# A change to a kernel

A Trainium2 kernel in Tile for eight cores. Each change is traced through the code before it is run; then its result is given, and at the end why.

## The inputs

From the reference program:

~~~python
kernel_name = 'mk_xattn_ffn_d1_seqx_r4_2b3bef'
~~~

The reference program's inputs, by name, type and shape, before any split over the cores:

~~~text
x: bfloat16 [8, 512, 512]
ctx_2048: bfloat16 [8, 1601, 512]
L0_xattn_wq: bfloat16 [512, 512]
L0_xattn_bq: bfloat16 [512]
L0_xattn_wkv: bfloat16 [1024, 512]
L0_xattn_bkv: bfloat16 [1024]
L0_xattn_wp: bfloat16 [512, 512]
L0_xattn_bp: bfloat16 [512]
L0_ffn_w_gate: bfloat16 [512, 8]
L0_ffn_wi_0: bfloat16 [8, 512, 256]
L0_ffn_wi_1: bfloat16 [8, 512, 256]
L0_ffn_wo: bfloat16 [8, 256, 512]
~~~

## The kernel

This version passes the check below.

~~~python
import contextlib
from collections import deque
import ml_dtypes
import numpy as np
from concourse import bass, mybir
from concourse.kernels.custom_comms.mesh import tile_mesh_allgather_device
F32 = mybir.dt.float32
BF16 = mybir.dt.bfloat16
I32 = mybir.dt.int32
U32 = mybir.dt.uint32
ACT = mybir.ActivationFunctionType
ALU = mybir.AluOpType
AX = mybir.AxisListType
ENG = mybir.EngineType
CORES = ("core_a", "core_b", "hbm")
P = 128
T = 512
D = 512
KD = D // P
M = 1601
NK = 13
MP = NK * P
H = 16
DH = 32
E = 8
FM = 256
EPS = 1e-5
MAGIC = 12582912.0
SCALE = 1.0 / float(np.sqrt(DH))
CHUNKS = ((0, 2), (2, 1), (3, 1))
DEN_LO, DEN_HI = 1e-30, 1e30
def input_shard_spec():
    return {"x": (CORES, None, None), "ctx_2048": (CORES, None, None)}
def kernel(tc, ins, outs):
    body(tc, ins, outs)
def body(tc, ins, outs):
    nc = tc.nc
    x, ctx, out = ins["x"], ins["ctx_2048"], outs[0]
    ident_dram = nc.inline_tensor(np.eye(P).astype(ml_dtypes.bfloat16))
    iota_dram = nc.inline_tensor(np.tile(np.arange(E, dtype=np.float32), (P, 1)))
    with contextlib.ExitStack() as st:
        cst = st.enter_context(tc.sbuf_pool(name="cst", bufs=1))
        wrk = st.enter_context(tc.sbuf_pool(name="wrk", bufs=2))
        pp = st.enter_context(tc.sbuf_pool(name="pp", bufs=6))
        ps = st.enter_context(tc.psum_pool(name="ps", bufs=1))
        pairs = [ps.tile([P, 2, 512], F32, name=f"pair{i}") for i in range(2)]
        singles = [ps.tile([P, 512], F32, name=f"single{i}") for i in range(4)]
        early_cm = tc.sbuf_pool(name="early", bufs=1)
        early = early_cm.__enter__()
        xs = cst.tile([P, 4, D], BF16, name="xs")
        wq = early.tile([P, 4, D], BF16, name="wq")
        wkv = ins["L0_xattn_wkv"]
        wkT = [early.tile([P, KD, P], BF16, name="wkT0"), early.tile([P, KD, 3 * P], BF16, name="wkTr")]
        wvT = early.tile([P, KD, D], BF16, name="wvT")
        cx = [early.tile([P, KD, 512], BF16, name="cxa"), early.tile([P, KD, 512], BF16, name="cxb"),
              early.tile([P, KD, 640], BF16, name="cxc")]
        ident = cst.tile([P, P], BF16, name="ident")
        iota8 = cst.tile([P, E], F32, name="iota8")
        bqt = cst.tile([P, 4], BF16, name="bqt")
        bkt = cst.tile([P, 4], BF16, name="bkt")
        bv = cst.tile([P, D], BF16, name="bv")
        bp = cst.tile([P, D], BF16, name="bp")
        wp = early.tile([P, 4, D], BF16, name="wp")
        wg = cst.tile([P, KD, E], BF16, name="wg")
        wi0 = cst.tile([P, E, KD, FM], BF16, name="wi0")
        wi1 = cst.tile([P, E, KD, FM], BF16, name="wi1")
        wo = cst.tile([P, E, 2, D], BF16, name="wo")
        xr = x[0].rearrange("(t p) d -> p t d", p=P)
        wqr = ins["L0_xattn_wq"].rearrange("(t p) d -> p t d", p=P)
        ld = nc.sync.dma_start
        ldT = nc.sync.dma_start_transpose
        ld(xs[:, 0:2, :], xr[:, 0:2, :])
        ldT(wkT[0][:], wkv[0:P, :])
        ld(wq[:, 0, :], wqr[:, 0, :])
        ldT(cx[0][:], ctx[0, 0:512, :])
        ld(bkt[:], ins["L0_xattn_bkv"][0:D].rearrange("(t p) -> p t", p=P))
        ld(ident[:], ident_dram[:])
        ldT(wvT[:], wkv[D:2 * D, :])
        ld(bqt[:], ins["L0_xattn_bq"].rearrange("(t p) -> p t", p=P))
        ld(bv[:], ins["L0_xattn_bkv"][D:2 * D].unsqueeze(0).broadcast_to([P, D]))
        ldT(cx[1][:], ctx[0, 512:1024, :])
        ld(cx[2][:, :, 576:577], ctx[0, 1600:1601, :].rearrange("o (k p) -> p k o", p=P))
        ldT(cx[2][:, :, 0:576], ctx[0, 1024:1600, :])
        ldT(wkT[1][:], wkv[P:D, :])
        ld(xs[:, 2:4, :], xr[:, 2:4, :])
        ld(wq[:, 1:4, :], wqr[:, 1:4, :])
        ld(wp[:], ins["L0_xattn_wp"].rearrange("(t p) d -> p t d", p=P))
        ld(iota8[:], iota_dram[:])
        ld(bp[:], ins["L0_xattn_bp"][:].unsqueeze(0).broadcast_to([P, D]))
        ld(wg[:], ins["L0_ffn_w_gate"].rearrange("(t p) e -> p t e", p=P))
        for e0 in (0, 4):
            ld(wi0[:, e0:e0 + 4], ins["L0_ffn_wi_0"][e0:e0 + 4].rearrange("e (k p) m -> p e k m", p=P))
            ld(wi1[:, e0:e0 + 4], ins["L0_ffn_wi_1"][e0:e0 + 4].rearrange("e (k p) m -> p e k m", p=P))
        for e0 in (0, 4):
            ld(wo[:, e0:e0 + 4], ins["L0_ffn_wo"][e0:e0 + 4].rearrange("e (k p) d -> p e k d", p=P))
        KT = [cst.tile([P, MP], BF16, name=f"KT{g}") for g in range(4)]
        QT = [cst.tile([P, T], BF16, name=f"QT{g}") for g in range(4)]
        V = [cst.tile([P, H, 34], BF16, name=f"V{j}") for j in range(NK)]
        ones = cst.tile([P, P], BF16, name="ones")
        recs = cst.tile([P, 4, H], F32, name="recs")
        oam = cst.tile([P, 4, 4], F32, name="oam")
        for g in range(4):
            nc.gpsimd.memset(KT[g][:, M:MP], 0.0)
        nc.gpsimd.memset(V[12][:], 0.0)
        for j in range(NK):
            nc.gpsimd.memset(V[j][:(P if j < 12 else 65), :, 32:33], 1.0)
        nc.gpsimd.memset(ones[:], 1.0)
        def scales(am, n=1):
            s = wrk.tile([P, n], F32, name=f"qs{n}")
            nc.vector.tensor_scalar(s[:], am, 1.0 / 127.0, 1e-8, op0=ALU.mult, op1=ALU.max)
            r = wrk.tile([P, n], F32, name=f"qr{n}")
            nc.vector.reciprocal(r[:], s[:])
            return s, r
        def absmax(dst, src):
            nc.vector.tensor_reduce(dst, src, axis=AX.X, op=ALU.max, apply_absolute_value=True)
        def quant(src, dst, s, r, eng=None):
            eng = eng or nc.vector
            rq = wrk.tile([P, D], F32, name="rq")
            eng.tensor_scalar(rq[:], src, r, MAGIC, op0=ALU.mult, op1=ALU.add)
            eng.tensor_scalar(dst, rq[:], MAGIC, s, op0=ALU.subtract, op1=ALU.mult)
        def qdq(src, dst):
            am = wrk.tile([P, 1], F32, name="am")
            absmax(am[:], src)
            s, r = scales(am[:])
            quant(src, dst, s[:], r[:])
        def rstd_of(dst, var, n=1):
            v = wrk.tile([P, 2, n], F32, name=f"nv{n}")
            nc.vector.tensor_scalar(v[:, 0, :], var, EPS, None, op0=ALU.add)
            nc.vector.tensor_scalar(v[:, 1, :], var, EPS, 0.25, op0=ALU.add, op1=ALU.mult)
            yi = wrk.tile([P, 2, n], I32, name=f"nyi{n}")
            nc.vector.tensor_scalar(yi[:, 1, :], v[:, 0, :].bitcast(I32), -0.5, float(0x5F3759DF), op0=ALU.mult, op1=ALU.add)
            y = yi[:, 1, :].bitcast(F32)
            a = wrk.tile([P, 6, n], F32, name=f"na{n}")
            nc.vector.tensor_tensor(a[:, 4, :], y, y, op=ALU.mult)
            nc.vector.tensor_tensor(a[:, 0, :], a[:, 4, :], v[:, 0, :], op=ALU.mult)
            nc.vector.scalar_tensor_tensor(a[:, 1, :], a[:, 0, :], -3.0, y, op0=ALU.add, op1=ALU.mult)
            nc.vector.tensor_tensor(a[:, 5, :], a[:, 1, :], a[:, 1, :], op=ALU.mult)
            nc.vector.tensor_tensor(a[:, 2, :], a[:, 5, :], v[:, 1, :], op=ALU.mult)
            nc.vector.scalar_tensor_tensor(a[:, 3, :], a[:, 2, :], -3.0, a[:, 1, :], op0=ALU.add, op1=ALU.mult)
            nc.vector.tensor_scalar(dst, a[:, 3, :], 0.25, None, op0=ALU.mult)
        pst = {"av": 0, "held": None, "clock": 0}
        used = {}
        def take(n):
            pst["clock"] += 1
            used[n] = pst["clock"]
            return n
        def lru():
            cand = [n for n in range(4) if n != pst["av"] and n != pst["held"]]
            return min(cand, key=lambda n: used.get(n, 0))
        def bank(kind="any", hold=False):
            n = take(lru())
            if hold:
                pst["held"] = n
            return singles[n][:]
        def next_av():
            n = lru()
            take(pst["av"])
            pst["av"] = n
            return singles[n][:, 0:264].rearrange("p (q h c) -> p q h c", q=2, h=4)
        def transpose4(src, b):
            v = b[:, 0:256].bitcast(BF16).rearrange("p (k c) -> p k c", k=4)
            for k in range(4):
                nc.tensor.transpose(v[:, k, :], src[:, k * P:(k + 1) * P], ident[:])
            return v
        def put_T(src, dst, kind, act=False):
            v = transpose4(src, bank(kind))
            if act:
                nc.scalar.copy(dst, v)
            else:
                nc.any.tensor_copy(dst, v)
        xT = early.tile([P, KD, T], BF16, name="xT")
        wqT = early.tile([P, KD, D], BF16, name="wqT")
        wpT = cst.tile([P, KD, D], BF16, name="wpT")
        xq = early.tile([P, 4, D], BF16, name="xq")
        wqq = early.tile([P, 4, D], BF16, name="wqq")
        wpq = early.tile([P, 4, D], BF16, name="wpq")
        def qproj(g, q0, q1, kind):
            pq = bank(kind)
            for k in range(KD):
                nc.tensor.matmul(pq[:, 0:q1 - q0], wqT[:, k, g * P:(g + 1) * P], xT[:, k, q0:q1], start=(k == 0), stop=(k == KD - 1))
            nc.vector.tensor_scalar(QT[g][:, q0:q1], pq[:, 0:q1 - q0], bqt[:, g:g + 1], None, op0=ALU.add)
        def kproj(g, b, kind, act=False):
            n = 512 if b < 3 else 65
            src = cx[b][:, :, 0:512] if b < 3 else cx[2][:, :, 512:577]
            w = wkT[0] if g == 0 else wkT[1][:, :, (g - 1) * P:g * P]
            pk = bank(kind)
            for k in range(KD):
                nc.tensor.matmul(pk[:, 0:n], w[:, k, :], src[:, k, :], start=(k == 0), stop=(k == KD - 1))
            dst = KT[g][:, b * 512:b * 512 + n]
            if act:
                nc.scalar.activation(dst, pk[:, 0:n], ACT.Identity, bias=bktf[:, g:g + 1])
            else:
                nc.vector.tensor_scalar(dst, pk[:, 0:n], bktf[:, g:g + 1], None, op0=ALU.add)
        def vproj(j, kind, evac=True):
            n = P if j < 12 else 65
            pc = min(j // 4, 2)
            c0 = (j - 4 * pc) * P
            pv = bank(kind)
            for k in range(KD):
                nc.tensor.matmul(pv[:n, :], cx[pc][:, k, c0:c0 + n], wvT[:, k, :], start=(k == 0), stop=(k == KD - 1))
            def finish():
                if evac:
                    nc.any.tensor_copy(V[j][:n, :, 0:32], pv[:n, :].rearrange("p (h d) -> p h d", h=H))
                else:
                    nc.scalar.copy(V[j][:n, :, 0:32], pv[:n, :].rearrange("p (h d) -> p h d", h=H))
            if not evac:
                return finish
            finish()
        fill_q = deque()
        def add(cost, fn, deadline=None, notbefore=-1):
            fill_q.append((cost, fn, deadline, notbefore))
        def fill(i, budget, spent, kind):
            while fill_q:
                cost, fn, dl, nb = fill_q[0]
                must = any(d is not None and d <= i for _, _, d, _ in fill_q)
                if not must and (spent >= budget or nb > i):
                    break
                fill_q.popleft()
                fn(kind)
                spent += cost
            return spent
        def drain():
            while fill_q:
                fill_q.popleft()[1]("any")
        def qk(b, hps):
            c, steps = b
            t0, QTL = CHUNKS[c]
            CQ, q0 = QTL * P, t0 * P
            for s, (g, j) in enumerate(steps):
                for hp in hps:
                    for h in range(2):
                        r = (hp * 2 + h) * 32
                        nc.tensor.matmul(pairs[hp][:, h, s * CQ:(s + 1) * CQ],
                                         KT[g][r:r + 32, j * P:(j + 1) * P], QT[g][r:r + 32, q0:q0 + CQ],
                                         start=True, stop=True)
            pts = []
            for hp in hps:
                pt = pp.tile([P, 2, 512], BF16, name="pt")
                nc.scalar.activation(pt[:], pairs[hp][:], ACT.Exp, scale=SCALE)
                pts.append(pt)
            return pts
        av = {}
        def avs(b, pts):
            c, steps = b
            t0, QTL = CHUNKS[c]
            CQ = QTL * P
            o = os_[c]
            for s, (g, j) in enumerate(steps):
                if j == 0:
                    av["t"] = next_av()
                a = av["t"]
                for hh in range(4):
                    for qt in range(QTL):
                        nc.tensor.matmul(a[:, qt, hh, :], pts[hh // 2][:, hh % 2, s * CQ + qt * P:s * CQ + (qt + 1) * P],
                                         V[j][:, g * 4 + hh, 0:33], start=(j == 0 and hh == 0 and qt == 0), stop=(j == NK - 1), skip_group_check=True)
                if j == NK - 1:
                    rec = recs[:, t0:t0 + QTL, g * 4:(g + 1) * 4]
                    nc.vector.reciprocal(rec, a[:, 0:QTL, :, 32])
                    nc.vector.tensor_tensor(o[:, :, g * P:(g + 1) * P].rearrange("p q (h d) -> p q h d", h=4),
                                            a[:, 0:QTL, :, 0:32], rec.unsqueeze(3).broadcast_to([P, QTL, 4, DH]), op=ALU.mult)
                    og = o[:, :, g * P:(g + 1) * P]
                    nc.gpsimd.tensor_tensor(og, og, bv[:, g * P:(g + 1) * P].unsqueeze(1).broadcast_to([P, QTL, P]), op=ALU.add)
                    nc.vector.tensor_reduce(oam[:, t0:t0 + QTL, g], o[:, :, g * P:(g + 1) * P], axis=AX.X, op=ALU.max, apply_absolute_value=True)
        def make_post(t0, QTL, o, y, base):
            CQ = QTL * P
            EP = 1 if QTL == 2 else 2
            sfx = "a" if t0 != 2 else "b"
            x2 = chp.tile([P, QTL, D], F32, name=f"x2_{sfx}")
            xnT = chp.tile([P, KD, CQ], BF16, name=f"xnT_{sfx}")
            Wb = chp.tile([P, E, CQ], BF16, name=f"Wb_{sfx}")
            it = chp.tile([P, E, 2, CQ], BF16, name=f"it_{sfx}")
            oq, oTs, xhs, xls, dgs = {}, {}, {}, {}, {}
            def a0(qt):
                oq[qt] = wrk.tile([P, D], BF16, name="oq")
                am = wrk.tile([P, 1], F32, name="am")
                nc.vector.tensor_reduce(am[:], oam[:, t0 + qt, :], axis=AX.X, op=ALU.max)
                s, r = scales(am[:])
                quant(o[:, qt, :], oq[qt][:], s[:], r[:])
            def a1(qt, kind):
                oTs[qt] = wrk.tile([P, KD, P], BF16, name="oT")
                put_T(oq[qt], oTs[qt][:], kind)
            def b1(qt, kind):
                t = t0 + qt
                xb = wrk.tile([P, D], F32, name="xb")
                nc.gpsimd.tensor_tensor(xb[:], xs[:, t, :], bp[:], op=ALU.add)
                py = bank(kind)
                for k in range(KD):
                    nc.tensor.matmul(py, oTs[qt][:, k, :], wpT[:, k, :], start=(k == 0), stop=(k == KD - 1))
                nc.vector.tensor_tensor(x2[:, qt, :], py, xb[:], op=ALU.add)
                s6 = wrk.tile([P, 6], F32, name="s6")
                mv = wrk.tile([P, 2], F32, name="mv2")
                nc.vector.bn_stats(s6[:], x2[:, qt, :])
                nc.vector.bn_aggr(mv[:], s6[:])
                rstd = wrk.tile([P, 1], F32, name="rstd2")
                rstd_of(rstd[:], mv[:, 1:2])
                xf = wrk.tile([P, D], F32, name="xf")
                nc.vector.tensor_scalar(xf[:], x2[:, qt, :], mv[:, 0:1], rstd[:], op0=ALU.subtract, op1=ALU.mult)
                xh = wrk.tile([P, D], BF16, name="xh")
                nc.vector.tensor_copy(xh[:], xf[:])
                xl = wrk.tile([P, D], BF16, name="xl")
                nc.gpsimd.tensor_tensor(xl[:], xf[:], xh[:], op=ALU.subtract)
                xhs[qt], xls[qt] = xh, xl
            def c1(qt, kind):
                put_T(xhs[qt], xnT[:, :, qt * P:(qt + 1) * P], kind)
            def c2(qt, kind):
                xlT = wrk.tile([P, KD, P], BF16, name="xlT")
                put_T(xls[qt], xlT[:], kind)
                xls[qt] = xlT
            def e1(qt, kind):
                pl = bank(kind)
                for i in range(2 * KD):
                    lhs = xnT[:, i % KD, qt * P:(qt + 1) * P] if i < KD else xls[qt][:, i % KD, :]
                    nc.tensor.matmul(pl[:, 0:E], lhs, wg[:, i % KD, :], start=(i == 0), stop=(i == 2 * KD - 1))
                lg = wrk.tile([P, E], F32, name="lg")
                nc.vector.tensor_copy(lg[:], pl[:, 0:E])
                m8 = wrk.tile([P, 8], F32, name="m8")
                i8 = wrk.tile([P, 8], U32, name="i8")
                nc.vector.max_with_indices(m8[:], i8[:], lg[:])
                i8f = wrk.tile([P, 2], F32, name="i8f")
                nc.vector.tensor_copy(i8f[:], i8[:, 0:2])
                df = wrk.tile([P, 1], F32, name="df")
                nc.vector.tensor_tensor(df[:], m8[:, 0:1], m8[:, 1:2], op=ALU.subtract)
                th = wrk.tile([P, 1], F32, name="tw")
                nc.scalar.activation(th[:], df[:], ACT.Tanh, scale=0.5)
                w12 = wrk.tile([P, 2], F32, name="w12")
                nc.vector.tensor_scalar(w12[:, 0:1], th[:], 0.25, 0.25, op0=ALU.mult, op1=ALU.add)
                nc.vector.tensor_scalar(w12[:, 1:2], th[:], -0.25, 0.25, op0=ALU.mult, op1=ALU.add)
                wa = wrk.tile([P, E], F32, name="wa")
                nc.vector.tensor_scalar(wa[:], iota8[:], i8f[:, 0:1], w12[:, 0:1], op0=ALU.is_equal, op1=ALU.mult)
                wb = wrk.tile([P, E], F32, name="wb")
                nc.vector.tensor_scalar(wb[:], iota8[:], i8f[:, 1:2], w12[:, 1:2], op0=ALU.is_equal, op1=ALU.mult)
                w = wrk.tile([P, E], F32, name="w")
                nc.vector.tensor_tensor(w[:], wa[:], wb[:], op=ALU.add)
                dg = wrk.tile([P, E, P], BF16, name="dg")
                nc.vector.tensor_tensor(dg[:], w[:].unsqueeze(2).broadcast_to([P, E, P]), ident[:].unsqueeze(1).broadcast_to([P, E, P]), op=ALU.mult)
                dgs[qt] = dg
            pend = []
            done = {"g": 0}
            def g1(qt, hf, kind):
                pw = bank(kind)
                nc.tensor.matmul(pw, ones[:], dgs[qt][:, hf * 4:(hf + 1) * 4, :].rearrange("p e c -> p (e c)"), start=True, stop=True)
                nc.vector.tensor_copy(Wb[:, hf * 4:(hf + 1) * 4, qt * P:(qt + 1) * P], pw.rearrange("p (e c) -> p e c", e=4))
                done["g"] += 1
                if done["g"] == 2 * QTL:
                    for f in pend:
                        f()
            def up(e, ms, kind):
                n = len(ms) * CQ
                ph = bank(kind)
                for which, wi in ((0, wi0), (1, wi1)):
                    for mi, m in enumerate(ms):
                        for k in range(KD):
                            nc.tensor.matmul(ph[:, which * n + mi * CQ:which * n + (mi + 1) * CQ], wi[:, e, k, m * P:(m + 1) * P], xnT[:, k, :],
                                             start=(k == 0), stop=(k == KD - 1))
                th = wrk.tile([P, 256], F32, name="th", bufs=3)
                nc.scalar.activation(th[:], ph[:, 0:n], ACT.Tanh, scale=0.5)
                sl = wrk.tile([P, 256], F32, name="sl", bufs=3)
                nc.vector.scalar_tensor_tensor(sl[:], th[:], 1.0, ph[:, 0:n], op0=ALU.add, op1=ALU.mult)
                hh = wrk.tile([P, 256], BF16, name="hh", bufs=6)
                nc.vector.tensor_tensor(hh[:], sl[:], ph[:, n:2 * n], op=ALU.mult)
                def weigh(eng=nc.gpsimd):
                    eng.tensor_tensor(it[:, e, ms[0]:ms[0] + len(ms), :], hh[:].rearrange("p (m c) -> p m c", c=CQ),
                                      Wb[:, e, :].unsqueeze(1).broadcast_to([P, len(ms), CQ]), op=ALU.mult)
                if done["g"] == 2 * QTL:
                    weigh(nc.vector if e == E - 1 else nc.gpsimd)
                else:
                    pend.append(weigh)
            po = {}
            def down(qt, piece):
                if piece == 0:
                    po[qt] = bank(hold=True)
                for e in range(piece * 2, piece * 2 + 2):
                    for m in range(2):
                        nc.tensor.matmul(po[qt], it[:, e, m, qt * P:(qt + 1) * P], wo[:, e, m, :], start=(e == 0 and m == 0), stop=(e == E - 1 and m == 1))
                if piece == 3:
                    pst["held"] = None
                    nc.vector.tensor_tensor(y[:, qt * D:(qt + 1) * D], po[qt], x2[:, qt, :], op=ALU.add)
            R = range(QTL)
            ups = [(e, ms) for e in range(E) for ms in (((0,), (1,)) if QTL == 2 else ((0, 1),))]
            for qt in R:
                a0(qt)
            for qt in R:
                add(0.27, lambda k, qt=qt: a1(qt, k), None, base + 2 + qt)
            for qt in R:
                add(1.05, lambda k, qt=qt: b1(qt, k), None, base + 3 + qt)
            for qt in R:
                add(0.27, lambda k, qt=qt: c1(qt, k), None, base + 6 + qt)
            for e, ms in ups[:1]:
                add(1.05, lambda k, e=e, ms=ms: up(e, ms, k), None, base + 6 + QTL)
            for qt in R:
                add(0.27, lambda k, qt=qt: c2(qt, k))
            for e, ms in ups[1:2]:
                add(1.05, lambda k, e=e, ms=ms: up(e, ms, k))
            for qt in R:
                add(0.3, lambda k, qt=qt: e1(qt, k))
            for e, ms in ups[2:5]:
                add(1.05, lambda k, e=e, ms=ms: up(e, ms, k))
            for qt in R:
                for hf in range(2):
                    add(0.3, lambda k, qt=qt, hf=hf: g1(qt, hf, k))
            for e, ms in ups[5:]:
                add(1.05, lambda k, e=e, ms=ms: up(e, ms, k))
            for qt in R:
                for pc in range(4):
                    add(1.05, lambda k, qt=qt, pc=pc: down(qt, pc))
        bktf = cst.tile([P, 4], F32, name="bktf")
        mv1 = cst.tile([P, 4, 2], F32, name="mv1")
        rstd1 = cst.tile([P, 4], F32, name="rstd1")
        nmr1 = cst.tile([P, 4], F32, name="nmr1")
        am1 = cst.tile([P, 12], F32, name="am1")
        def ln_stats(ts):
            a, b = ts[0], ts[-1] + 1
            for t in ts:
                s6 = wrk.tile([P, 6], F32, name="s6")
                nc.vector.bn_stats(s6[:], xs[:, t, :])
                nc.vector.bn_aggr(mv1[:, t, :], s6[:])
            rstd_of(rstd1[:, a:b], mv1[:, a:b, 1], b - a)
            nc.vector.scalar_tensor_tensor(nmr1[:, a:b], mv1[:, a:b, 0], -1.0, rstd1[:, a:b], op0=ALU.mult, op1=ALU.mult)
        def ln_apply(t, act):
            xn = wrk.tile([P, D], F32, name="xf")
            if act:
                nc.scalar.activation(xn[:], xs[:, t, :], ACT.Identity, bias=nmr1[:, t:t + 1], scale=rstd1[:, t:t + 1])
            else:
                nc.vector.tensor_scalar(xn[:], xs[:, t, :], mv1[:, t, 0:1], rstd1[:, t:t + 1], op0=ALU.subtract, op1=ALU.mult)
            return xn
        with tc.manual_schedule(engines={ENG.PE, ENG.DVE, ENG.Activation}):
            warm = cst.tile([P, 2], F32, name="warm")
            epst = cst.tile([P, 1], F32, name="epst")
            nc.vector.memset(warm[:], 0.0)
            nc.vector.memset(epst[:], EPS)
            nc.scalar.activation(warm[:, 0:1], warm[:, 1:2], ACT.Sqrt, bias=epst[:])
            for t in range(2):
                s6 = wrk.tile([P, 6], F32, name="s6")
                nc.vector.bn_stats(s6[:], xs[:, t, :])
                nc.vector.bn_aggr(mv1[:, t, :], s6[:])
            sd = cst.tile([P, 2], F32, name="sd1")
            nc.scalar.activation(sd[:], mv1[:, 0:2, 1], ACT.Sqrt, bias=epst[:])
            nc.scalar.activation(warm[:, 0:1], warm[:, 1:2], ACT.Exp)
            absmax(am1[:, 4:5], wq[:, 0, :])
            nc.vector.reciprocal(rstd1[:, 0:2], sd[:])
            xn0 = ln_apply(0, False)
            absmax(am1[:, 0:1], xn0[:])
            xn1 = ln_apply(1, False)
            s, r = scales(am1[:, 0:1])
            absmax(am1[:, 1:2], xn1[:])
            quant(xn0[:], xq[:, 0, :], s[:], r[:])
            s, r = scales(am1[:, 1:2])
            sw, rw = scales(am1[:, 4:5])
            nc.vector.tensor_copy(bktf[:], bkt[:])
            kproj(0, 0, "any", act=True)
            put_T(xq[:, 0, :], xT[:, :, 0:P], "any", act=True)
            vproj_mm0 = vproj(0, "any", evac=False)
            quant(xn1[:], xq[:, 1, :], s[:], r[:])
            quant(wq[:, 0, :], wqq[:, 0, :], sw[:], rw[:])
            vproj_mm0()
            put_T(xq[:, 1, :], xT[:, :, P:2 * P], "any", act=True)
            put_T(wqq[:, 0, :], wqT[:, :, 0:P], "any", act=True)
            qproj(0, 0, 256, "any")
        def qw(t, src, dst):
            qdq(src[:, t, :], dst[:, t, :])
        def need_k(g, b):
            return max((13 * g + 4 * b) // 2 - 1, 0)
        def qx(t):
            xn = ln_apply(t, False)
            qdq(xn[:], xq[:, t, :])
        add(1.05, lambda k: kproj(0, 1, k), need_k(0, 1))
        for j in range(1, NK):
            add(1.05, lambda k, j=j: vproj(j, k), j // 2 + 1)
            if j == 2:
                add(0.0, lambda k: qw(1, wq, wqq))
            if j == 5:
                add(1.05, lambda k: kproj(0, 2, k), need_k(0, 2))
            if j == 8:
                add(0.3, lambda k: put_T(wqq[:, 1, :], wqT[:, :, P:2 * P], k))
            if j == 9:
                add(0.2, lambda k: kproj(0, 3, k), need_k(0, 3))
                add(0.55, lambda k: qproj(1, 0, 256, k), need_k(1, 0))
                add(1.05, lambda k: kproj(1, 0, k), need_k(1, 0))
        add(0.0, lambda k: qw(2, wq, wqq))
        for b in range(1, 4):
            add(1.05 if b < 3 else 0.2, lambda k, b=b: kproj(1, b, k), need_k(1, b))
        add(0.0, lambda k: qw(3, wq, wqq))
        for g in (2, 3):
            add(0.3, lambda k, g=g: put_T(wqq[:, g, :], wqT[:, :, g * P:(g + 1) * P], k))
            add(1.05, lambda k, g=g: kproj(g, 0, k), need_k(g, 0))
            add(0.55, lambda k, g=g: qproj(g, 0, 256, k), need_k(g, 0))
            for b in range(1, 4):
                add(1.05 if b < 3 else 0.2, lambda k, g=g, b=b: kproj(g, b, k), need_k(g, b))
            if g == 2:
                add(0.0, lambda k: (ln_stats((2, 3)), qx(2), qx(3)))
        add(0.3, lambda k: put_T(xq[:, 2, :], xT[:, :, 2 * P:3 * P], k))
        add(0.3, lambda k: put_T(xq[:, 3, :], xT[:, :, 3 * P:4 * P], k))
        for t in range(4):
            add(0.0, lambda k, t=t: qw(t, wp, wpq))
        for g in range(4):
            add(0.55, lambda k, g=g: qproj(g, 256, T, k))
        for t in range(4):
            add(0.3, lambda k, t=t: put_T(wpq[:, t, :], wpT[:, :, t * P:(t + 1) * P], k))
        y0 = cst.tile([P, 2 * D], BF16, name="y0")
        y1 = cst.tile([P, D], BF16, name="y1")
        y2 = cst.tile([P, D + 2], BF16, name="y2")
        os_ = [cst.tile([P, q, D], F32, name=f"o{t}") for t, q in CHUNKS]
        def gather(c, y, w):
            t0, QTL = CHUNKS[c]
            every_t = evp.tile([P, 8, 2 * D], BF16, name="every")
            every = every_t[:].rearrange("p r w -> p (r w)")[:, 0:8 * w].rearrange("p (r w) -> p r w", w=w)
            tile_mesh_allgather_device(tc, every, y[:, 0:w], "R p f -> S p R f", replica_groups=[list(range(8))])
            for r in range(8):
                nc.sync.dma_start(out[r, t0 * P:(t0 + QTL) * P].rearrange("(t p) d -> p t d", p=P), every[:, r, 0:QTL * D].rearrange("p (t d) -> p t d", d=D))
            return every
        bursts, first = [], {}
        for c, (t0, QTL) in enumerate(CHUNKS):
            ns = 512 // (QTL * P)
            steps = [(g, j) for g in range(4) for j in range(NK)]
            first[len(bursts)] = c
            bursts += [(c, steps[i:i + ns]) for i in range(0, len(steps), ns)]
        ys = (y0, y1, y2)
        BUDGET = (1.15, 1.7, 1.7)
        with tc.manual_schedule(engines={ENG.PE}):
            prev, early_pts, credit = None, [], 0.0
            for i, b in enumerate(bursts):
                pts = early_pts + qk(b, (1,) if early_pts else (0, 1))
                early_pts = []
                credit += BUDGET[b[0]]
                ready = sum(f[0] for f in fill_q if f[3] <= i)
                must = any(f[2] is not None and f[2] <= i for f in fill_q)
                dense = must or (credit >= 2.0 and ready >= 1.0)
                sp = 0.0
                if dense:
                    sp = fill(i, 1.0, 0.0, "any")
                if prev is not None:
                    avs(*prev)
                if i in first and i > 0:
                    c = first[i] - 1
                    if c == 0:
                        drain()
                        early_cm.__exit__(None, None, None)
                        evp = st.enter_context(tc.sbuf_pool(name="evp", bufs=1))
                        chp = evp
                    else:
                        add(0.0, lambda k, c=c: gather(c - 1, ys[c - 1], CHUNKS[c - 1][1] * D))
                    make_post(CHUNKS[c][0], CHUNKS[c][1], os_[c], ys[c], i)
                if dense:
                    sp = fill(i, 2.0, sp, "any")
                    credit = min(credit - sp, 2.0)
                elif i + 1 < len(bursts):
                    early_pts = qk(bursts[i + 1], (0,))
                prev = (b, pts)
            avs(*prev)
            add(0.0, lambda k: gather(1, y1, D))
            make_post(CHUNKS[2][0], CHUNKS[2][1], os_[2], y2, 0)
            drain()
            gather(2, y2, D)
~~~

## The check

Each version is built for the chip and then run in the instruction-level simulator with its race detector on. The run must end, and the outputs must be finite and agree with the reference within bounds. A version can fail by a data race, a semaphore race, a deadlock, NaN or inf, wrong values, a read of memory that it has not written, or a refusal by the build. The simulator fills memory that was never written with NaN and refuses most reads of bytes that still belong to an earlier tile. Tile gives a tile its slot at its first write; tiles of one tag take their slots in the order in which the code first writes them, while other ready work may be reordered; a deadlock over slots is found when the kernel is built. The race detector takes semaphore waits and drains, with what follows from them, as order. Queue order serves between TensorE's matmuls and transposes, except in the row-tile case below; on another engine it does not order a compute instruction's write after an earlier compute instruction's read, whatever the distance. It also counts as data races, when nothing orders them, two engines on one PSUM bank and 32-partition quadrant, reads included; two matmuls from different row tiles of one tiling mode into one bank and quadrant; and two Pool instructions in which different Q7 cores both read or both write the same 16 partitions, the cores being counted from each operand's start partition. A wait on an engine's compute instruction covers its earlier compute instructions. Most reads of SBUF or PSUM bytes last written under another tensor's name are refused, padding included.

## Change 1, to the kernel above

~~~diff
--- before.py
+++ after.py
@@ -206,22 +206,41 @@
             if not evac:
                 return finish
             finish()
-        fill_q = deque()
-        def add(cost, fn, deadline=None, notbefore=-1):
-            fill_q.append((cost, fn, deadline, notbefore))
-        def fill(i, budget, spent, kind):
-            while fill_q:
-                cost, fn, dl, nb = fill_q[0]
-                must = any(d is not None and d <= i for _, _, d, _ in fill_q)
-                if not must and (spent >= budget or nb > i):
+        bulk, chain = deque(), []
+        clk = {"now": 0.0}
+        def add(cost, fn, deadline=None, ready=None):
+            bulk.append((cost, fn, deadline, ready))
+        def next_item(i, force=False):
+            if any(x[2] is not None and x[2] <= i for x in bulk):
+                return bulk.popleft()
+            for n, st_ in enumerate(chain):
+                if st_["at"]() <= clk["now"]:
+                    chain.pop(n)
+                    return (st_["cost"], st_["fn"], None, None)
+            if bulk and (bulk[0][3] is None or bulk[0][3]()):
+                return bulk.popleft()
+            if force and chain:
+                st_ = chain.pop(0)
+                return (st_["cost"], st_["fn"], None, None)
+            return None
+        def fill(i, budget):
+            spent = 0.0
+            while True:
+                must = any(x[2] is not None and x[2] <= i for x in bulk)
+                if not must and spent >= budget:
                     break
-                fill_q.popleft()
-                fn(kind)
-                spent += cost
+                it_ = next_item(i)
+                if it_ is None:
+                    break
+                it_[1]("any")
+                spent += it_[0]
+                clk["now"] += it_[0]
             return spent
         def drain():
-            while fill_q:
-                fill_q.popleft()[1]("any")
+            while bulk or chain:
+                it_ = next_item(10 ** 6, True)
+                it_[1]("any")
+                clk["now"] += it_[0]
         def qk(b, hps):
             c, steps = b
             t0, QTL = CHUNKS[c]
@@ -261,7 +280,7 @@
                     og = o[:, :, g * P:(g + 1) * P]
                     nc.gpsimd.tensor_tensor(og, og, bv[:, g * P:(g + 1) * P].unsqueeze(1).broadcast_to([P, QTL, P]), op=ALU.add)
                     nc.vector.tensor_reduce(oam[:, t0:t0 + QTL, g], o[:, :, g * P:(g + 1) * P], axis=AX.X, op=ALU.max, apply_absolute_value=True)
-        def make_post(t0, QTL, o, y, base):
+        def make_post(t0, QTL, o, y, then=None):
             CQ = QTL * P
             EP = 1 if QTL == 2 else 2
             sfx = "a" if t0 != 2 else "b"
@@ -298,7 +317,7 @@
                 xh = wrk.tile([P, D], BF16, name="xh")
                 nc.vector.tensor_copy(xh[:], xf[:])
                 xl = wrk.tile([P, D], BF16, name="xl")
-                nc.gpsimd.tensor_tensor(xl[:], xf[:], xh[:], op=ALU.subtract)
+                nc.vector.tensor_tensor(xl[:], xf[:], xh[:], op=ALU.subtract)
                 xhs[qt], xls[qt] = xh, xl
             def c1(qt, kind):
                 put_T(xhs[qt], xnT[:, :, qt * P:(qt + 1) * P], kind)
@@ -377,32 +396,41 @@
                     nc.vector.tensor_tensor(y[:, qt * D:(qt + 1) * D], po[qt], x2[:, qt, :], op=ALU.add)
             R = range(QTL)
             ups = [(e, ms) for e in range(E) for ms in (((0,), (1,)) if QTL == 2 else ((0, 1),))]
+            t_ = {}
+            start = clk["now"]
+            def step(name, qt, cost, fn, at):
+                def run(k):
+                    fn(k)
+                    t_[name, qt] = clk["now"] + cost
+                chain.append(dict(cost=cost, fn=run, at=at))
+            def after(name, qt, lat):
+                return lambda: t_[name, qt] + lat if (name, qt) in t_ else 1e9
+            def open_bulk():
+                for e, ms in ups:
+                    add(1.05, lambda k, e=e, ms=ms: up(e, ms, k), None, lambda: done["g"] == 2 * QTL or len(pend) < 5)
+                for qt in R:
+                    for pc in range(4):
+                        add(1.05, lambda k, qt=qt, pc=pc: down(qt, pc), None, lambda: done["g"] == 2 * QTL)
+                if then is not None:
+                    add(0.0, then)
+            def c1_(qt, k):
+                c1(qt, k)
+                if qt == QTL - 1:
+                    open_bulk()
             for qt in R:
                 a0(qt)
             for qt in R:
-                add(0.27, lambda k, qt=qt: a1(qt, k), None, base + 2 + qt)
+                step("a", qt, 0.27, lambda k, qt=qt: a1(qt, k), lambda qt=qt: start + 1.8 + qt)
             for qt in R:
-                add(1.05, lambda k, qt=qt: b1(qt, k), None, base + 3 + qt)
+                step("b", qt, 1.05, lambda k, qt=qt: b1(qt, k), after("a", qt, 1.0))
             for qt in R:
-                add(0.27, lambda k, qt=qt: c1(qt, k), None, base + 6 + qt)
-            for e, ms in ups[:1]:
-                add(1.05, lambda k, e=e, ms=ms: up(e, ms, k), None, base + 6 + QTL)
+                step("c", qt, 0.27, lambda k, qt=qt: c1_(qt, k), after("b", qt, 4.4))
             for qt in R:
-                add(0.27, lambda k, qt=qt: c2(qt, k))
-            for e, ms in ups[1:2]:
-                add(1.05, lambda k, e=e, ms=ms: up(e, ms, k))
-            for qt in R:
-                add(0.3, lambda k, qt=qt: e1(qt, k))
-            for e, ms in ups[2:5]:
-                add(1.05, lambda k, e=e, ms=ms: up(e, ms, k))
+                step("d", qt, 0.27, lambda k, qt=qt: c2(qt, k), after("b", qt, 5.0))
+                step("e", qt, 0.3, lambda k, qt=qt: e1(qt, k), after("d", qt, 1.0))
             for qt in R:
                 for hf in range(2):
-                    add(0.3, lambda k, qt=qt, hf=hf: g1(qt, hf, k))
-            for e, ms in ups[5:]:
-                add(1.05, lambda k, e=e, ms=ms: up(e, ms, k))
-            for qt in R:
-                for pc in range(4):
-                    add(1.05, lambda k, qt=qt, pc=pc: down(qt, pc))
+                    step("g", qt, 0.3, lambda k, qt=qt, hf=hf: g1(qt, hf, k), after("e", qt, 4.5))
         bktf = cst.tile([P, 4], F32, name="bktf")
         mv1 = cst.tile([P, 4, 2], F32, name="mv1")
         rstd1 = cst.tile([P, 4], F32, name="rstd1")
@@ -515,19 +543,16 @@
             first[len(bursts)] = c
             bursts += [(c, steps[i:i + ns]) for i in range(0, len(steps), ns)]
         ys = (y0, y1, y2)
-        BUDGET = (1.15, 1.7, 1.7)
+        BUDGET = (1.12, 1.6, 1.6)
+        def post(c):
+            make_post(CHUNKS[c][0], CHUNKS[c][1], os_[c], ys[c], lambda k, c=c: gather(c, ys[c], CHUNKS[c][1] * D))
         with tc.manual_schedule(engines={ENG.PE}):
-            prev, early_pts, credit = None, [], 0.0
+            prev, credit = None, 0.0
+            pts = qk(bursts[0], (0,))
             for i, b in enumerate(bursts):
-                pts = early_pts + qk(b, (1,) if early_pts else (0, 1))
-                early_pts = []
+                began = clk["now"]
                 credit += BUDGET[b[0]]
-                ready = sum(f[0] for f in fill_q if f[3] <= i)
-                must = any(f[2] is not None and f[2] <= i for f in fill_q)
-                dense = must or (credit >= 2.0 and ready >= 1.0)
-                sp = 0.0
-                if dense:
-                    sp = fill(i, 1.0, 0.0, "any")
+                pts = pts + qk(b, (1,))
                 if prev is not None:
                     avs(*prev)
                 if i in first and i > 0:
@@ -537,17 +562,14 @@
                         early_cm.__exit__(None, None, None)
                         evp = st.enter_context(tc.sbuf_pool(name="evp", bufs=1))
                         chp = evp
-                    else:
-                        add(0.0, lambda k, c=c: gather(c - 1, ys[c - 1], CHUNKS[c - 1][1] * D))
-                    make_post(CHUNKS[c][0], CHUNKS[c][1], os_[c], ys[c], i)
-                if dense:
-                    sp = fill(i, 2.0, sp, "any")
-                    credit = min(credit - sp, 2.0)
-                elif i + 1 < len(bursts):
-                    early_pts = qk(bursts[i + 1], (0,))
+                    post(c)
+                credit -= fill(i, 1.0 if credit >= 0.5 else 0.0)
                 prev = (b, pts)
+                if i + 1 < len(bursts):
+                    pts = qk(bursts[i + 1], (0,))
+                    credit -= fill(i, credit if credit >= 0.5 else 0.0)
+                credit = min(credit, 2.0)
+                clk["now"] = max(clk["now"] + 1.15, began + 1.85)
             avs(*prev)
-            add(0.0, lambda k: gather(1, y1, D))
-            make_post(CHUNKS[2][0], CHUNKS[2][1], os_[2], y2, 0)
+            post(2)
             drain()
-            gather(2, y2, D)
~~~

### Trace

1. Hunks in order.
- Hunk 1: `fill_q` becomes a FIFO `bulk` plus a list `chain` with a model clock `clk`. `fill` loses its `spent` and `kind` arguments, and the fourth field of an item is now a ready predicate.
- Hunk 2: `make_post` takes `then` instead of `base`.
- Hunk 3: the `xl` subtraction moves from Pool to DVE (tags `xl`, `xf`, `xh`, all SBUF).
- Hunk 4: the post steps a, b, c, d, e, g go to `chain`. The `up` and `down` items go to `bulk`, opened by the last `c1`, and the gather follows as `then`.
- Hunks 5 and 6: in the main loop `qk(b, (1,))` comes first, then `avs(*prev)`, then a fill, then `qk(bursts[i + 1], (0,))`, then a second fill. Budgets become 1.12/1.6/1.6. The tiles touched include `pt`, `pairs`, `singles`, `QT`, `KT` and `V`.

2. Hunk 3. `nc.vector.tensor_tensor(xl[:], xf[:], xh[:], op=ALU.subtract)` has two SBUF inputs, both starting at partition 0, so they share a quadrant. The hang clause the Trainium skill gives for VectorE needs inputs in different quadrants, so it does not apply. F32 minus BF16 into BF16 in SBUF is an ordinary DVE operand set. This is legal.

3. `chain` order for one chunk. Does a step run before its producer? The entries are a0, a1, b0, b1, c0, c1, d0, e0, d1, e1, then the g steps. `after` returns 1e9 until the named step has run. `c` is due at b+4.4 and `d` at b+5.0, with `c` earlier in the list, so `xnT` is written before `e1` reads it. Forced pops take `chain.pop(0)`, whose predecessors have already gone. The order of b0 and b1 follows that of a0 and a1, so `open_bulk` runs after both `c1` transposes. `up` therefore reads a full `xnT`.

4. `hh` has `bufs=6`. Can deferred `weigh` calls exhaust it? The predicate `done["g"] == 2 * QTL or len(pend) < 5` allows at most five pending. The next chunk's `up` items stand behind this chunk's `down` items in the FIFO, and those need `done["g"] == 2 * QTL`. There are enough slots.

5. `pp` has `bufs=6` and each burst writes two `pt` tiles. `qk(i+1,(0,))` writes tile 2i+2, whose slot held tile 2i-4 of burst i-2. Its reader `avs` was issued in iteration i-1. No cycle arises here.

6. Columns 256 and up of `QT[0]` are read by `qk(bursts[26],(0,))`, which iteration 25 emits before the drain of iteration 26. Is `qproj(0, 256, T)` done by then? The deadlines alone bring the spending to 27.3 by i=22. At i=24 the credit is 25·1.12 − 27.3 = 0.7, so `fill(24, 1.0)` runs. It pops `kproj(3,3)` (0.2), the two `put_T` items (0.6), four zero-cost `qw` items, and then `qproj(0, 256, T)`. That is one burst early, so the columns are written.

7. K deadlines against the new place of the fill. `need_k(0,1)` is 4//2−1 = 1. Key block 1 starts at step 4, which is burst 2. The fill of iteration 1 runs `kproj(0,1)` at the latest before `qk(bursts[2],(0,))`, which stands after that fill. The last one, `need_k(3,3)` = 51//2−1 = 24, serves burst 25 in the same way. K deadlines hold.

8. V deadlines. The unchanged line is `add(1.05, lambda k, j=j: vproj(j, k), j // 2 + 1)`. Burst j//2 consumes `V[j]`, and its `avs` is issued in iteration j//2+1. In the old loop a due deadline made `dense` true and `fill(i, 1.0, 0.0, "any")` stood before `avs(*prev)`, so that deadline was just enough. In the new loop `avs(*prev)` comes before `credit -= fill(...)`. Does other spending bring V forward in time?

9. First trips.
- Before the loop, only `vproj(0, "any", evac=False)` and its finish have run, and `pts = qk(bursts[0], (0,))` is issued.
- i=0: credit is 1.12 and `prev` is None. The fill has budget 1.0 and nothing is due at 0, because the least deadline is 1. It pops the head, `kproj(0,1)`, cost 1.05. Now `spent >= budget` and the loop breaks. Credit is 0.07. `qk(bursts[1],(0,))` follows, and the second fill has budget 0.0 and pops nothing.
- i=1: `qk(bursts[1],(1,))`, then `avs(*prev)` for burst 0, whose steps are (0,0) and (0,1). For j=1 its matmuls read `V[j][:, g * 4 + hh, 0:33]`, that is `V[1]`, columns 0:33 of heads 0 to 3.
- Only after that does the fill of i=1 find deadline 1 due and pop `vproj(1)`.

10. Who wrote `V[1]` before that read? Its setup is `nc.gpsimd.memset(V[j][...], :, 32:33], 1.0)`, so only column 32. The full memset `nc.gpsimd.memset(V[12][:], 0.0)` covers `V[12]` alone. Columns 0:32 of `V[1]` come only from the copy in `finish()` of `vproj(1)`, which the code emits later. Dependencies are recorded in code order and PE is under `manual_schedule`, so the matmul takes no wait on that copy, and the later copy is ordered behind the matmul. The read meets bytes never written, on every schedule.

11. The pattern repeats. In iteration 2, burst 1 reads `V[2]` and `V[3]`, both with deadline 2 and both still in the queue: the fill of i=1 had credit 1.19, spent 1.05 on `vproj(1)` and left 0.14, so its second fill did nothing. The shift affects later V tiles likewise.

12. Cross-chunk tags in `evp`: chunks 0 and 2 share `x2_a`, `xnT_a`, `Wb_a` and `it_a` with one buffer. Chain steps of chunk 2 may overtake chunk 0's `down` items if many remain at the last drain. Supply over 26 bursts is about 41.6 less idle early bursts, against about 33.5 of chunk 0 work and chunk 1 chain work. This is tight, but only a possible slot deadlock.

13. Weighing. The certain fault is the read of `V[1]` columns 0:32 in `avs` of burst 0 before any write. The NaN fill would carry it into the `singles` accumulator and onward, but the unwritten read itself is met first. The slot question of step 12 is merely possible. The forecast is a failure by a read of never-written memory, with NaN as its nearest alternative form.

Verdict before the run: it reads memory that it has not written, or goes out of bounds (chance of passing: 3 in 100).

### Result

The version read memory that it had not written, or went out of bounds.

~~~text
concourse.bass_interp.WorkerFailure: Worker process crashed during simulation: 1 (exit code 1), 2 (exit code 1), 3 (exit code 1), 4 (exit code 1), 5 (exit code 1), 6 (exit code 1), 7 (exit code 1), 8 (exit code 1)
Worker 1 raised RuntimeError: Attempt to read data for sbuf tensor V1_170 (id: 34) accessed memory that's partially uninitialized
(The other workers' errors are in this exception's `raised`, and on stderr.)
~~~

## Trying a fix

Steps 8 to 10 already found this fault. `V1_170 (id: 34)` is `V[1]`, partially uninitialized because only column 32 was set; all eight workers stop on it. A repair must emit `vproj(j)` by iteration `j // 2`, before the earlier `avs(*prev)`; every `V` deadline comes from one line.

~~~diff
--- before.py
+++ after.py
@@ -494,5 +494,5 @@
         add(1.05, lambda k: kproj(0, 1, k), need_k(0, 1))
         for j in range(1, NK):
-            add(1.05, lambda k, j=j: vproj(j, k), j // 2 + 1)
+            add(1.05, lambda k, j=j: vproj(j, k), j // 2)
             if j == 2:
                 add(0.0, lambda k: qw(1, wq, wqq))
~~~

Iteration 0 now pops `kproj(0, 1)` and `vproj(1)`, and each later V tile is copied in the iteration before its `avs`. K deadlines keep their margin. By i=22 the forced spending is still 27.3, so `qproj(0, 256, T)` still lands at i=24. Counting from i=26, chunk 0's last `down` falls about three units before `post(2)`, so the shared `x2_a` slot should not deadlock. That thin margin, or another hidden fault, is the remaining risk. Chance of passing: 85 in 100.

The patched version passed the check.

The pass confirms the new deadline in simulation; the patched version was not run on a chip. The patch cures the fault: each `vproj` is emitted ahead of its reader. It gives up one iteration of slack for the V projections and no part of the change. "A repair must emit `vproj(j)` by iteration `j // 2`" is too strict: a fill of the due items placed before `avs(*prev)`, as in the old loop, would keep the old deadline in time (not run). "all eight workers stop on it" goes too far: eight crashed, and the message prints the `V` error for Worker 1 only.

## Why change 1 failed

The deciding rule comes from the code: a value must be emitted before its reader, because dependencies follow code order, so that a copy emitted later is ordered behind the matmul and the matmul never waits for it. Before the change, a due deadline made `dense` true, and the `dense` branch filled ahead of `avs`, which made `j // 2 + 1` just early enough. A chip would be harmed too (not run): the matmul would take whatever bytes lie there.

The trace in hindsight. The forecast was right. Steps 8 to 10 decided it, and they hold: the moved fill, the i=0 and i=1 trips, and the search for a writer of `V[1]`. The recounts agree: 27.3 of spending by i=22, credit 0.7 at i=24, and 41.6 against about 33.5 in step 12. Step 11 holds for lateness, though `V[12]` would read zeros from its memset rather than unwritten bytes. The slot doubt of step 12 concerns code that the patched version also has; it built and ran, so that doubt did not come true there. No step rests on left-out lines.

To carry over. When a software-pipelined loop moves its filler work from before a consumer to after it, recheck every deadline against the new position, running the first two iterations by hand. A deadline equal to the consumer's iteration is then one iteration too late.
